# A change to a kernel

A Trainium2 kernel in Tile. Each change is traced through the code before it is run; then its result is given, and at the end why.

## The inputs

The reference program's inputs, by name, type and shape:

~~~text
x: float32 [128, 64, 128]
ctx_1024: float32 [128, 64, 128]
L0_attn_Wq: float32 [128, 1024]
L0_attn_bq: float32 [1024]
L0_attn_Wk: float32 [128, 1024]
L0_attn_bk: float32 [1024]
L0_attn_Wv: float32 [128, 1024]
L0_attn_bv: float32 [1024]
L0_attn_Wproj: float32 [1024, 128]
L0_attn_bproj: float32 [128]
L0_attn_wq_feat: float32 [64, 32]
L0_attn_wk_feat: float32 [64, 32]
L0_xattn_Wq: float32 [128, 128]
L0_xattn_bq: float32 [128]
L0_xattn_Wk: float32 [128, 128]
L0_xattn_bk: float32 [128]
L0_xattn_Wv: float32 [128, 128]
L0_xattn_bv: float32 [128]
L0_xattn_Wo: float32 [128, 128]
L0_xattn_bo: float32 [128]
L0_ffn_W_fc: float32 [512, 128]
L0_ffn_ln_w: float32 [512]
L0_ffn_ln_b: float32 [512]
L0_ffn_W_proj: float32 [128, 512]
~~~

## The kernel

This version passes the check below.

~~~python
from contextlib import ExitStack
import concourse.bass as bass
import concourse.tile as tile
from concourse import mybir
from concourse.masks import make_identity
from concourse._compat import with_exitstack
FP = mybir.dt.float32
FR = mybir.dt.float32r
BF = mybir.dt.bfloat16
AF = mybir.ActivationFunctionType
ALU = mybir.AluOpType
AX = mybir.AxisListType
PSUM = bass.MemoryType.PSUM
DRAM = bass.MemoryType.DRAM
P = 128
S = 64
GT = 4
GN = GT * P
NB = GN // S
H1, DH, F = 16, 64, 32
H2, HD = 16, 8
NC1 = H1 * F // P
NC2 = H2 // 2
FF = 512
NFC = FF // P
LN_EPS = 1e-5
D_EPS = 1e-6
Q_EPS = 1e-6
Q_ROLES = (0, 1, 2, 0, 1, 0)
K_ROLES = (0, 0, 0, 1, 1, 2)
R2 = 16 * len(Q_ROLES)
@with_exitstack
def decoder_block(
    ctx: ExitStack, tc: tile.TileContext, x, cx, xTd, cTd,
    a_wqT, a_bq, a_wkT, a_bk, a_wvT, a_bv, a_wp, a_bp, a_fq, a_fk,
    c_wqT, c_bq, c_wkT, c_bk, c_wvT, c_bv, c_woT, c_bo,
    f_w1T, f_lw, f_lb, f_w2T, out,
):
    nc = tc.nc
    B, S_, D = x.shape
    assert S_ == S and D == P and (B * S) % GN == 0
    NG = B * S // GN
    xf = x.rearrange("b s d -> (b s) d").rearrange("(g t p) d -> g p t d", t=GT, p=P)
    xs = x.rearrange("(g b) s d -> g s b d", b=NB)
    of = out.rearrange("b s d -> (b s) d").rearrange("(g t p) d -> g p t d", t=GT, p=P)
    cst = ctx.enter_context(tc.tile_pool(name="cst", bufs=1))
    ps2 = ctx.enter_context(tc.tile_pool(name="ps2", bufs=2, space=PSUM))
    ps1 = ctx.enter_context(tc.tile_pool(name="ps1", bufs=4, space=PSUM))
    dr = ctx.enter_context(tc.tile_pool(name="dr", bufs=2, space=DRAM))
    dr1 = ctx.enter_context(tc.tile_pool(name="dr1", bufs=1, space=DRAM))
    x2d = dr1.tile([NG, P, GT, D], FP, name="x2d")
    def two():
        return ps2.tile([P, 2, 512], FP, tag="two", name="two")
    def one():
        return ps1.tile([P, 512], FP, tag="one", name="one")
    ident = cst.tile([P, P], FP, name="ident")
    make_identity(nc, ident)
    mhalf = cst.tile([P, GT], FP, name="mhalf")
    nc.gpsimd.memset(mhalf, -0.5)
    selw = cst.tile([P, 256], FR, name="selw")
    nc.vector.memset(selw.bitcast(FP), 0.0)
    nc.vector.memset(selw[:, 127:128].bitcast(FP), 1.0)
    hmask = cst.tile([P, NC1, H1], FP, name="hmask")
    nc.gpsimd.memset(hmask, 0.0)
    for c in range(NC1):
        for j in range(4):
            nc.gpsimd.memset(hmask[32 * j : 32 * j + 32, c, 4 * c + j : 4 * c + j + 1], 1.0)
    mlo = cst.tile([P, 1], FP, name="mlo")
    nc.vector.memset(mlo, 0.0)
    nc.vector.memset(mlo[32:64, :], -1.0)
    nc.vector.memset(mlo[96:128, :], -1.0)
    hm2 = cst.tile([P, 2], FP, name="hm2")
    vbd = cst.tile([P, NB, H2, HD + 1], FP, name="vbd")
    nc.vector.memset(vbd, 0.0)
    for hh in range(2):
        vv = vbd.rearrange("p b (c hh) e -> p b c hh e", hh=2)[64 * hh : 64 * hh + 64, :, :, hh, HD : HD + 1]
        nc.vector.memset(vv, 1.0)
    NK = 2
    kbds = [cst.tile([P, NC2, 2, 2, S], BF, name=f"kbd{i}") for i in range(NK)]
    di4 = cst.tile([P, GT, 4, 32], FP, name="di4")
    nc.vector.memset(di4, 0.0)
    for r in (0, 2):
        nc.vector.memset(di4[:, :, r, H1 : H1 + 1], 1.0)
    wqh = cst.tile([P, H1 * F], FR, name="wqh")
    wql = cst.tile([P, H1 * F], FR, name="wql")
    wkh = cst.tile([P, H1 * F], FR, name="wkh")
    wkl = cst.tile([P, H1 * F], FR, name="wkl")
    bqk = cst.tile([P, NC1], FP, name="bqk")
    U = cst.tile([P, H1, D], FP, name="U")
    WB = cst.tile([P, D], FR, name="WB")
    E = cst.tile([P, NC1, P], FR, name="E")
    cwqh = cst.tile([P, P], FR, name="cwqh")
    cwql = cst.tile([P, P], FR, name="cwql")
    cwkh = cst.tile([P, P], FR, name="cwkh")
    cwkl = cst.tile([P, P], FR, name="cwkl")
    cwvT = cst.tile([P, 2, NC2, HD], FP, name="cwvT")
    cwoT = cst.tile([P, P], FP, name="cwoT")
    cbq = cst.tile([P, 1], FP, name="cbq")
    cbk = cst.tile([P, 1], FP, name="cbk")
    bo_bc = cst.tile([P, D], FP, name="bo_bc")
    w1T = cst.tile([P, FF], FR, name="w1T")
    w2T = cst.tile([P, NFC, D], FP, name="w2T")
    cb_bc = cst.tile([P, D], FP, name="cb_bc")
    ns_bc = cst.tile([P, D], FP, name="ns_bc")
    def bcast_rows(v, n):
        return v.rearrange("(o n) -> o n", o=1).to_broadcast([P, n])
    NP = H1 // 2
    with tc.tile_pool(name="prep", bufs=1) as pp:
        wT = {}
        for nm, src in (("k", a_wkT), ("q", a_wqT), ("v", a_wvT)):
            wT[nm] = pp.tile([P, NP, D], FP, name=f"wT{nm}")
        fbd = {}
        for nm, f in (("k", a_fk), ("q", a_fq)):
            t = pp.tile([P, 2 * F], FP, name=f"fbd{nm}")
            nc.vector.memset(t, 0.0)
            nc.scalar.dma_start(out=t[0:64, 0:F], in_=f)
            nc.scalar.dma_start(out=t[64:128, F : 2 * F], in_=f)
            fbd[nm] = t
        for nm, src in (("k", a_wkT), ("q", a_wqT), ("v", a_wvT)):
            nc.sync.dma_start(out=wT[nm], in_=src.rearrange("(n p) d -> p n d", p=P))
        wp = pp.tile([P, NP, D], FP, name="wp")
        nc.scalar.dma_start(out=wp, in_=a_wp.rearrange("(n p) e -> p n e", p=P))
        bcol = {}
        for nm, bsrc in (("q", a_bq), ("k", a_bk), ("v", a_bv)):
            t = pp.tile([P, NP], FP, name=f"bcol{nm}")
            nc.gpsimd.dma_start(out=t, in_=bsrc.rearrange("(n p) -> p n", p=P))
            bcol[nm] = t
        bp1 = pp.tile([1, D], FP, name="bp1")
        nc.gpsimd.dma_start(out=bp1, in_=a_bp.rearrange("(o n) -> o n", o=1))
        cw = {}
        for nm, w in (("q", c_wqT), ("k", c_wkT), ("v", c_wvT)):
            t = pp.tile([P, P], FP, name=f"cw{nm}")
            nc.scalar.dma_start(out=t, in_=w)
            cw[nm] = t
        nc.scalar.dma_start(out=cwoT, in_=c_woT)
        nc.gpsimd.dma_start(out=cbq, in_=c_bq.rearrange("(p o) -> p o", o=1))
        nc.gpsimd.dma_start(out=cbk, in_=c_bk.rearrange("(p o) -> p o", o=1))
        cbv = pp.tile([P, 1], FP, name="cbv")
        nc.gpsimd.dma_start(out=cbv, in_=c_bv.rearrange("(p o) -> p o", o=1))
        bo_in = pp.tile([P, D], FP, name="bo_in")
        nc.gpsimd.dma_start(out=bo_in, in_=bcast_rows(c_bo, D))
        w1 = pp.tile([P, FF], FP, name="w1")
        w2 = pp.tile([P, NFC, D], FP, name="w2")
        nc.scalar.dma_start(out=w1, in_=f_w1T)
        nc.scalar.dma_start(out=w2, in_=f_w2T.rearrange("(c p) e -> p c e", p=P))
        lw = pp.tile([P, NFC], FP, name="lw")
        lb = pp.tile([P, NFC], FP, name="lb")
        nc.gpsimd.dma_start(out=lw, in_=f_lw.rearrange("(c p) -> p c", p=P))
        nc.gpsimd.dma_start(out=lb, in_=f_lb.rearrange("(c p) -> p c", p=P))
        ones = pp.tile([P, P], FP, name="ones")
        nc.vector.memset(ones, 1.0)
        def parts(h, l, src):
            nc.scalar.copy(h, src)
            nc.vector.tensor_tensor(l, src, h, ALU.subtract)
        for nm, h, l in (("k", wkh, wkl), ("q", wqh, wql)):
            ps = one()
            for n in range(NP):
                nc.tensor.matmul(ps[:, n * 64 : n * 64 + 64], lhsT=wT[nm][:, n, :], rhs=fbd[nm], start=True, stop=True)
            parts(h, l, ps)
        ps = one()
        for n in range(NP):
            for i, nm in enumerate("qk"):
                nc.tensor.matmul(ps[64 * (n % 2) : 64 * (n % 2) + 64, n // 2 : n // 2 + 1], lhsT=fbd[nm],
                                 rhs=bcol[nm][:, n : n + 1], start=(i == 0), stop=(i == 1))
        nc.vector.tensor_copy(bqk, ps[:, 0:NC1])
        hm4 = pp.tile([P, NC1, 4, 32], FP, name="hm4")
        nc.vector.memset(hm4, 0.0)
        nc.vector.tensor_copy(hm4[:, :, 0:2, 0:H1], hmask[:, :, None, :].to_broadcast([P, NC1, 2, H1]))
        ps = one()
        for c in range(NC1):
            nc.tensor.transpose(ps[:, c * P : c * P + P], hm4[:, c].rearrange("p r h -> p (r h)"), ident)
        nc.vector.tensor_copy(E.rearrange("h c p -> h (c p)"), ps)
        kfull = pp.tile([P, H2], FP, name="kfull")
        nc.gpsimd.memset(kfull, 1.0)
        nc.gpsimd.affine_select(out=kfull, in_=kfull, compare_op=ALU.is_ge, fill=0.0, base=0,
                                pattern=[[-HD, H2]], channel_multiplier=1)
        nc.gpsimd.affine_select(out=kfull, in_=kfull, compare_op=ALU.is_ge, fill=0.0, base=HD - 1,
                                pattern=[[HD, H2]], channel_multiplier=-1)
        nc.vector.tensor_reduce(hm2, kfull.rearrange("p (j h) -> p h j", h=2), AX.X, ALU.add)
        par = pp.tile([P, 2], FP, name="par")
        nc.vector.tensor_reduce(par, ident.rearrange("p (j h) -> p h j", h=2), AX.X, ALU.add)
        for kbd in kbds:
            kv = kbd.rearrange("p c b h k -> p (c b) h k")
            for h in range(2):
                nc.vector.tensor_copy(kv[R2 : R2 + 4, :, h, :],
                                      par[R2 : R2 + 4, h : h + 1, None].to_broadcast([4, 2 * NC2, S]))
        for n0 in range(0, NP, 4):
            ps = two()
            for n in range(n0, n0 + 4):
                for hh in range(2):
                    r = slice(64 * hh, 64 * hh + 64)
                    nc.tensor.matmul(ps[:, hh, (n - n0) * P : (n - n0 + 1) * P], lhsT=wT["v"][r, n, :], rhs=wp[r, n, :],
                                     start=True, stop=True)
            nc.scalar.copy(
                U.rearrange("d (n hh) e -> d n hh e", hh=2)[:, n0 : n0 + 4, :, :],
                ps.rearrange("d hh (n e) -> d n hh e", n=4),
            )
        bsel = pp.tile([P, NP, 4, 32], FP, name="bsel")
        nc.vector.memset(bsel, 0.0)
        for n in range(NP):
            for hh in range(2):
                nc.vector.memset(bsel[64 * hh : 64 * hh + 64, n, :, 2 * n + hh : 2 * n + hh + 1], -D_EPS)
        for r in (0, 2):
            nc.vector.memset(bsel[:, :, r, H1 : H1 + 1], 1.0)
        b1row = pp.tile([1, 4, 32], FP, name="b1row")
        nc.vector.memset(b1row, 0.0)
        for r in (0, 2):
            nc.vector.memset(b1row[:, r, H1 : H1 + 1], 1.0)
        bselv = bsel.rearrange("p n r h -> p n (r h)")
        nc.vector.tensor_tensor(bselv, bselv, bcol["v"][:, :, None].to_broadcast([P, NP, P]), ALU.mult)
        ps = one()
        for n in range(NP):
            nc.tensor.matmul(ps[:, 0:D], lhsT=bselv[:, n, :], rhs=wp[:, n, :], start=(n == 0), stop=False)
        nc.tensor.matmul(ps[:, 0:D], lhsT=b1row.rearrange("p r h -> p (r h)"), rhs=bp1, start=False, stop=True)
        wbh = pp.tile([P, D], FR, name="wbh")
        nc.scalar.copy(wbh, ps[:, 0:D])
        nhalf = pp.tile([P, 1], FP, name="nhalf")
        nc.vector.memset(nhalf, 0.0)
        nc.vector.memset(nhalf[64:128, :], -1.0)
        nc.vector.scalar_tensor_tensor(WB, wbh, nhalf, ps[:, 0:D], ALU.mult, ALU.add)
        parts(cwkh, cwkl, cw["k"])
        parts(cwqh, cwql, cw["q"])
        nc.vector.tensor_copy(cwvT, cw["v"].rearrange("p (c hh e) -> p hh c e", hh=2, e=HD))
        cbv_bc = pp.tile([P, P], FP, name="cbv_bc")
        nc.vector.tensor_scalar(cbv_bc, ones, cbv, None, ALU.mult)
        ps = one()
        nc.tensor.matmul(ps[:, 0:D], lhsT=cbv_bc, rhs=cwoT, start=True, stop=True)
        nc.vector.tensor_add(bo_bc, ps[:, 0:D], bo_in)
        def ternary(t, wf, tag):
            s = pp.tile([P, 1], FP, name=f"s{tag}")
            nc.vector.tensor_reduce(s, wf, AX.X, ALU.add, apply_absolute_value=True)
            ps = one()
            nc.tensor.matmul(ps[:, 0:1], lhsT=ones, rhs=s, start=True, stop=True)
            gam = pp.tile([P, 1], FP, name=f"gam{tag}")
            nc.vector.tensor_scalar(gam, ps[:, 0:1], 1.0 / (P * FF), Q_EPS, ALU.mult, ALU.add)
            hi = pp.tile([P, 1], FP, name=f"hi{tag}")
            lo = pp.tile([P, 1], FP, name=f"lo{tag}")
            nc.vector.tensor_scalar(hi, gam, 0.5, None, ALU.mult)
            nc.vector.tensor_scalar(lo, gam, -0.5, None, ALU.mult)
            neg = pp.tile([P, FF], FP, name=f"neg{tag}")
            nc.vector.tensor_scalar(neg, wf, lo, None, ALU.is_lt)
            nc.vector.scalar_tensor_tensor(t, wf, hi, neg, ALU.is_gt, ALU.subtract)
        ternary(w1T, w1, "1")
        w2p = pp.tile([P, NFC, D], FP, name="w2p")
        ternary(w2p.rearrange("p c d -> p (c d)"), w2.rearrange("p c d -> p (c d)"), "2")
        lb_bc = pp.tile([P, NFC, P], FP, name="lb_bc")
        nc.vector.tensor_copy(lb_bc, lb[:, :, None].to_broadcast([P, NFC, P]))
        for c in range(NFC):
            nc.vector.tensor_scalar(w2T[:, c, :], w2p[:, c, :], lw[:, c : c + 1], None, ALU.mult)
        ps = one()
        for c in range(NFC):
            nc.tensor.matmul(ps[:, 0:D], lhsT=lb_bc[:, c, :], rhs=w2p[:, c, :], start=(c == 0), stop=(c == NFC - 1))
        nc.vector.tensor_copy(cb_bc, ps[:, 0:D])
        ps = one()
        for c in range(NFC):
            nc.tensor.matmul(ps[:, 0:D], lhsT=ones, rhs=w2T[:, c, :], start=(c == 0), stop=(c == NFC - 1))
        nc.vector.tensor_scalar(ns_bc, ps[:, 0:D], -1.0, None, ALU.mult)
    st = ctx.enter_context(tc.tile_pool(name="st", bufs=3))
    def rstd_of(mv):
        v = st.tile([P, GT], FP, tag="veps", name="veps")
        nc.gpsimd.tensor_scalar(v, mv[:, :, 1], LN_EPS, 0.0, ALU.add, ALU.add)
        r = st.tile([P, GT], FP, tag="rstd", name="rstd")
        nc.gpsimd.tensor_tensor(r, v, mhalf, ALU.pow)
        return r
    def stats(mv, t, src):
        s = st.tile([P, 6], FP, tag="bns", name="bns")
        nc.vector.bn_stats(s, src)
        nc.vector.bn_aggr(mv[:, t, :], s)
    def normalize(dst, src, mv, r, t):
        nc.gpsimd.tensor_scalar(dst, src, mv[:, t, 0:1], r[:, t : t + 1], ALU.subtract, ALU.mult)
    def hi_pool(h, src):
        nc.gpsimd.tensor_scalar(h, src, 1.0, 0.0, ALU.mult, ALU.add)
    def lo_pool(l, src, h):
        nc.gpsimd.tensor_tensor(l, src, h, ALU.subtract)
    def product3(ps, lh, ll, rh, rl, start=True, stop=True):
        nc.tensor.matmul(ps, lhsT=lh, rhs=rh, start=start, stop=False)
        nc.tensor.matmul(ps, lhsT=lh, rhs=rl, start=False, stop=False)
        nc.tensor.matmul(ps, lhsT=ll, rhs=rh, start=False, stop=stop)
    with tc.tile_pool(name="l2", bufs=2) as l2, tc.tile_pool(name="g1", bufs=1) as g1, \
            tc.tile_pool(name="t2", bufs=2) as t2, tc.tile_pool(name="big", bufs=3) as big:
        loaded = {}
        def load(g):
            n = slice(g * GN, g * GN + GN)
            xT = g1.tile([P, GN], FP, tag="xT", name="xT")
            nc.sync.dma_start(out=xT, in_=xTd[:, n])
            xd = g1.tile([P, NB, D], FP, tag="xd", name="xd")
            for r in range(2):
                nc.sync.dma_start(out=xd[64 * r : 64 * r + 64], in_=xs[g])
            cT = l2.tile([P, GN], FP, tag="cT", name="cT")
            nc.sync.dma_start(out=cT, in_=cTd[:, n])
            xg = l2.tile([P, GT, D], FP, tag="xg", name="xg")
            nc.sync.dma_start(out=xg, in_=xf[g])
            yield 0.30
            xTh = g1.tile([P, GN], FR, tag="xTh", name="xTh")
            xTl = g1.tile([P, GN], FR, tag="xTl", name="xTl")
            hi_pool(xTh, xT)
            lo_pool(xTl, xT, xTh)
            yield 0.7
            xdh = g1.tile([P, NB, D], FR, tag="xdh", name="xdh")
            xdl = g1.tile([P, NB, D], FR, tag="xdl", name="xdl")
            for k in range(2):
                r = slice(4 * k, 4 * k + 4)
                hi_pool(xdh[:, r], xd[:, r])
                lo_pool(xdl[:, r], xd[:, r], xdh[:, r])
            loaded[g] = (xTh, xTl, xdh, xdl, xg, cT)
        def attn(g, res):
            xTh, xTl, xdh, xdl, xg, cT = loaded.pop(g)
            A = big.tile([P, NB, H1 * F], FR, tag="big", name="A")
            for t in range(GT):
                n = slice(t * P, t * P + P)
                ps = one()
                product3(ps, xTh[:, n], xTl[:, n], wkh, wkl)
                kp = t2.tile([P, H1 * F], FP, tag="tmp", name="kp")
                nc.scalar.activation(kp, ps, AF.Exp)
                kh = t2.tile([P, H1 * F], FR, tag="kh", name="kh")
                nc.scalar.activation(kh, ps, AF.Exp)
                kl = t2.tile([P, H1 * F], FR, tag="kl", name="kl")
                nc.vector.tensor_tensor(kl, kp, kh, ALU.subtract)
                for b in range(2):
                    for i, k in enumerate((kh, kl)):
                        nc.sync.dma_start(out=A[64 * i : 64 * i + 64, 2 * t + b, :].bitcast(FP),
                                          in_=k[64 * b : 64 * b + 64, :].bitcast(FP))
                yield 0.02 * (t + 1)
            qp = g1.tile([P, NC1, GN], FP, tag="qp", name="qp")
            for c in range(NC1):
                ps = one()
                n = slice(c * P, c * P + P)
                product3(ps, wqh[:, n], wql[:, n], xTh, xTl)
                nc.scalar.activation(qp[:, c, :], ps, AF.Exp, bias=bqk[:, c : c + 1])
                yield 0.1 + 0.02 * c
            ps = one()
            for b in range(NB):
                nc.tensor.matmul(ps, lhsT=selw[:, 127 - b : 255 - b], rhs=A[:, b, :], start=(b == 0), stop=(b == NB - 1))
            ks8 = t2.tile([P, H1 * F], FP, tag="tmp", name="ks8")
            nc.scalar.copy(ks8[0:NB, :], ps[0:NB, :])
            yield 0.23
            gT = big.tile([P, H1, NB, F], FP, tag="big", name="gT")
            for t in range(GT):
                gps = two()
                for b in range(2):
                    nc.tensor.matmul(gps[:, b, :], lhsT=xdh[:, 2 * t + b, :], rhs=A[:, 2 * t + b, :], start=True, stop=False)
                    nc.tensor.matmul(gps[:, b, :], lhsT=xdl[:, 2 * t + b, :], rhs=A[:, 2 * t + b, :], start=False, stop=True)
                nc.scalar.copy(gT[:, :, 2 * t : 2 * t + 2, :].rearrange("p h b f -> p b h f"),
                               gps.rearrange("p b (h f) -> p b h f", f=F))
                yield 0.26 + 0.03 * t
            ps = one()
            for c in range(NC1):
                nc.tensor.transpose(ps[:, c * NB : c * NB + NB], ks8[0:NB, c * P : c * P + P], ident[0:NB, 0:NB])
            kblk = g1.tile([P, NC1, NB, H1], FP, tag="kblk", name="kblk")
            nc.vector.tensor_tensor(
                kblk, hmask[:, :, None, :].to_broadcast([P, NC1, NB, H1]),
                ps[:, 0 : NC1 * NB].rearrange("p (c b) -> p c b", b=NB)[:, :, :, None].to_broadcast([P, NC1, NB, H1]),
                ALU.mult)
            yield 0.37
            cTh = g1.tile([P, GN], FR, tag="cTh", name="cTh")
            cTl = g1.tile([P, GN], FR, tag="cTl", name="cTl")
            hi_pool(cTh, cT)
            lo_pool(cTl, cT, cTh)
            M = big.tile([P, 2, H1, D], FP, tag="big", name="M")
            for k in range(2):
                for h0 in (0, 8):
                    mps = two()
                    for i in range(8):
                        h = h0 + i
                        nc.tensor.matmul(mps[:, i // 4, (i % 4) * D : (i % 4) * D + D],
                                         lhsT=gT[:, h, 4 * k : 4 * k + 4, :].rearrange("p b f -> p (b f)"),
                                         rhs=U[:, h, :], start=True, stop=True)
                        if i % 4 == 3:
                            yield 0.38 + 0.055 * (2 * k + h0 / 8 + i / 8)
                    nc.scalar.copy(M[:, k, h0 : h0 + 8, :].rearrange("p h e -> p (h e)"), mps.rearrange("p a n -> p (a n)"))
            m = big.tile([P, 4, 2, NC1, D], FP, tag="big", name="m")
            for j in range(4):
                for b in range(4):
                    nc.sync.dma_start(
                        out=m[32 * j : 32 * j + 32, b].rearrange("p k c e -> p (k c) e"),
                        in_=M.rearrange("p k (c j) e -> p (k c) j e", j=4)[32 * b : 32 * b + 32, :, j, :])
            yield 0.61
            ps = one()
            for t in range(GT):
                for c in range(NC1):
                    nc.tensor.matmul(ps[:, t * 2 * H1 : (t + 1) * 2 * H1], lhsT=qp[:, c, t * P : t * P + P],
                                     rhs=kblk[:, c, 2 * t : 2 * t + 2, :], start=(c == 0), stop=(c == NC1 - 1))
                if t == 1:
                    yield 0.66
            dd = t2.tile([P, GT, H1], FP, tag="dd", name="dd")
            for b in range(2):
                r = slice(64 * b, 64 * b + 64)
                nc.vector.tensor_scalar(dd[r], ps[r, 0 : GT * 2 * H1].rearrange("p (t b h) -> p t b h", b=2, h=H1)[:, :, b, :],
                                        D_EPS, None, ALU.add)
            nc.vector.reciprocal(dd, dd)
            nc.vector.tensor_copy(di4[:, :, :, 0:H1], dd[:, :, None, :].to_broadcast([P, GT, 4, H1]))
            yield 0.73
            ps = one()
            for t in range(GT):
                nc.tensor.transpose(ps[:, t * P : t * P + P], di4[:, t].rearrange("p r h -> p (r h)"), ident)
            dh = g1.tile([P, GN], FR, tag="dh", name="dh")
            nc.scalar.copy(dh, ps)
            dT = g1.tile([P, GN], FR, tag="dT", name="dT")
            nc.vector.scalar_tensor_tensor(dT, dh, mlo, ps, ALU.mult, ALU.add)
            yield 0.75
            for c in range(NC1):
                ps = one()
                nc.tensor.matmul(ps, lhsT=E[:, c, :], rhs=dT, start=True, stop=True)
                nc.vector.tensor_tensor(qp[:, c, :], qp[:, c, :], ps, ALU.mult)
                if c % 2:
                    yield 0.77
            x1 = l2.tile([P, GT, D], FP, tag="x1", name="x1")
            mv = st.tile([P, GT, 2], FP, tag="mv1", name="mv1")
            for t in range(GT):
                yps = one()
                nc.tensor.matmul(yps[:, 0:D], lhsT=dT[:, t * P : t * P + P], rhs=WB, start=True, stop=False)
                for c in range(NC1):
                    for b in range(2):
                        q = 2 * t + b
                        nc.tensor.matmul(yps[64 * b : 64 * b + 64, 0:D], lhsT=qp[:, c, 64 * q : 64 * q + 64],
                                         rhs=m[:, q % 4, q // 4, c, :], start=False, stop=(c == NC1 - 1))
                nc.vector.tensor_tensor(x1[:, t, :], yps[:, 0:D], xg[:, t, :], ALU.add)
                stats(mv, t, x1[:, t, :])
                yield 0.80 + 0.05 * t
            rs = rstd_of(mv)
            for t in range(GT):
                normalize(x1[:, t, :], x1[:, t, :], mv, rs, t)
            res[g] = (x1, cT, cTh, cTl)
        def pieces(ps, bias, roles, rep):
            pc = t2.tile([P, 3, GN], BF, tag="pc", name="pc")
            nc.scalar.activation(pc[:, 0, :], ps, AF.Identity, bias=bias)
            r = t2.tile([P, GN], FP, tag="tmp", name="pr")
            nc.vector.scalar_tensor_tensor(r, ps, bias, pc[:, 0, :], ALU.add, ALU.subtract)
            hi_pool(pc[:, 1, :], r)
            lo_pool(pc[:, 2, :], r, pc[:, 1, :])
            d = dr.tile([3, P, GN], BF, tag="pcd", name="pcd")
            nc.sync.dma_start(out=d.rearrange("r p n -> p r n"), in_=pc)
            for i, k in enumerate(roles):
                nc.sync.dma_start(out=rep[16 * i : 16 * i + 16], in_=d[k].rearrange("(c e) n -> e c n", e=16))
        def cross(g, x1, cT, cTh, cTl):
            krep = g1.tile([P, NC2, GN], BF, tag="krep", name="krep")
            qrep = g1.tile([P, NC2, GN], BF, tag="qrep", name="qrep")
            ps = one()
            product3(ps, cwkh, cwkl, cTh, cTl)
            pieces(ps, cbk, K_ROLES, krep)
            yield 0.04
            ps = one()
            for t in range(GT):
                nc.tensor.matmul(ps[:, t * P : t * P + P], lhsT=cT[:, t * P : t * P + P],
                                 rhs=cwvT.rearrange("p hh c e -> p (hh c e)"), start=True, stop=True)
            v5 = ps.rearrange("p (t hh c e) -> p t hh c e", t=GT, hh=2, e=HD)
            o6 = vbd.rearrange("p (t b) (c hh) e -> p t b c hh e", b=2, hh=2)
            for b in range(2):
                for hh in range(2):
                    nc.vector.tensor_copy(o6[64 * hh : 64 * hh + 64, :, b, :, hh, 0:HD], v5[64 * b : 64 * b + 64, :, hh])
            yield 0.08
            ps = one()
            for t in range(GT):
                nc.tensor.transpose(ps[:, t * P : t * P + P], x1[:, t, :], ident)
            x1h = g1.tile([P, GN], FR, tag="x1h", name="x1h")
            x1l = g1.tile([P, GN], FR, tag="x1l", name="x1l")
            nc.scalar.copy(x1h, ps)
            nc.vector.tensor_tensor(x1l, ps, x1h, ALU.subtract)
            xb = g1.tile([P, GT, D], FP, tag="xb", name="xb")
            nc.gpsimd.tensor_tensor(xb, x1, bo_bc[:, None, :].to_broadcast([P, GT, D]), ALU.add)
            yield 0.11
            ps = one()
            product3(ps, cwqh, cwql, x1h, x1l)
            pieces(ps, cbq, Q_ROLES, qrep)
            yield 0.28
            mx = t2.tile([P, NC2, NB], FP, tag="mx", name="mx")
            for t in range(GT):
                qbd = t2.tile([P, NC2, 2, 2, S], BF, tag="qbd", name="qbd")
                for h in range(2):
                    nc.vector.tensor_scalar(qbd[0:R2, :, :, h, :],
                                            qrep[0:R2, :, t * P : t * P + P].rearrange("p c (b k) -> p c b k", k=S),
                                            hm2[0:R2, h : h + 1], None, ALU.mult)
                sps = two()
                for b in range(2):
                    n = slice(t * P + 64 * b, t * P + 64 * b + 64)
                    for c in range(NC2):
                        nc.tensor.matmul(sps[:, b, c * S : c * S + S], lhsT=qbd[0:R2, c, b].rearrange("p h q -> p (h q)"),
                                         rhs=krep[0:R2, c, n], start=True, stop=True)
                nc.vector.tensor_reduce(mx[:, :, 2 * t : 2 * t + 2].rearrange("p c b -> p b c"),
                                        sps.rearrange("p b (c k) -> p b c k", k=S), AX.X, ALU.max)
                yield 0.32 + 0.04 * t
            ps = one()
            nc.tensor.transpose(ps[0:64, 0:P], mx.rearrange("p c b -> p (c b)"), ident)
            mn = t2.tile([64, 2, P], BF, tag="mn", name="mn")
            nc.scalar.activation(mn[:, 0, :], ps[0:64, 0:P], AF.Identity, scale=-1.0)
            nc.vector.scalar_tensor_tensor(mn[:, 1, :], ps[0:64, 0:P], -1.0, mn[:, 0, :], ALU.mult, ALU.subtract)
            md = dr.tile([64, 4, S], BF, tag="md", name="md")
            nc.sync.dma_start(out=md, in_=mn.rearrange("p r (h q) -> p (r h) q", q=S))
            nc.sync.dma_start(out=qrep[R2 : R2 + 4].rearrange("p c (b q) -> p (c b) q", q=S), in_=md.rearrange("n r q -> r n q"))
            mv = st.tile([P, GT, 2], FP, tag="mv2", name="mv2")
            x2 = l2.tile([P, GT, D], FP, tag="x2", name="x2")
            def keys(t):
                kbd = kbds[t % NK]
                for h in range(2):
                    nc.vector.tensor_scalar(kbd[0:R2, :, :, h, :],
                                            krep[0:R2, :, t * P : t * P + P].rearrange("p c (b k) -> p c b k", k=S),
                                            hm2[0:R2, h : h + 1], None, ALU.mult)
                return kbd
            kb = {0: keys(0)}
            yield 0.58
            pts = {}
            cps = None
            for t in range(GT + 1):
                if t < GT:
                    kbd = kb.pop(t)
                    sps = two()
                    for b in range(2):
                        n = slice(t * P + 64 * b, t * P + 64 * b + 64)
                        for c in range(NC2):
                            nc.tensor.matmul(sps[:, b, c * S : c * S + S],
                                             lhsT=kbd[0 : R2 + 4, c, b].rearrange("p h k -> p (h k)"),
                                             rhs=qrep[0 : R2 + 4, c, n], start=True, stop=True)
                    pt = t2.tile([P, 2, NC2, S], FP, tag="pt", name="pt")
                    nc.scalar.activation(pt.rearrange("p b c q -> p (b c q)"), sps.rearrange("p b n -> p (b n)"),
                                         AF.Exp, scale=HD ** -0.5)
                    pts[t] = pt
                    if t + 1 < GT:
                        kb[t + 1] = keys(t + 1)
                    yield 0.62 + 0.08 * t
                if t:
                    u = t - 1
                    pt = pts.pop(u)
                    if u % 2 == 0:
                        cps = one()
                    for c in range(NC2):
                        for b in range(2):
                            o = (u % 2) * H2 * (HD + 1) + 2 * c * (HD + 1)
                            nc.tensor.matmul(cps[64 * b : 64 * b + 64, o : o + 2 * (HD + 1)], lhsT=pt[:, b, c, :],
                                             rhs=vbd[:, 2 * u + b, 2 * c : 2 * c + 2, :].rearrange("p h e -> p (h e)"),
                                             start=True, stop=True)
                    yield 0.66 + 0.08 * t
                    if u % 2:
                        c4 = cps[:, 0 : 2 * H2 * (HD + 1)].rearrange("p (t h e) -> p t h e", t=2, h=H2)
                        rs = t2.tile([P, 2, H2], FP, tag="rs", name="rs")
                        nc.vector.reciprocal(rs, c4[:, :, :, HD])
                        cn = t2.tile([P, 2, H2, HD], FP, tag="cn", name="cn")
                        nc.vector.tensor_tensor(cn, c4[:, :, :, 0:HD], rs[:, :, :, None].to_broadcast([P, 2, H2, HD]), ALU.mult)
                        yield 0.68 + 0.08 * t
                        ps = one()
                        for i in range(2):
                            nc.tensor.transpose(ps[:, i * P : i * P + P], cn[:, i].rearrange("p h e -> p (h e)"), ident)
                        cnT = t2.tile([P, 2, P], FP, tag="cnT", name="cnT")
                        nc.scalar.copy(cnT.rearrange("p i n -> p (i n)"), ps[:, 0 : 2 * P])
                        yield 0.7 + 0.08 * t
                        ps = one()
                        for i in range(2):
                            nc.tensor.matmul(ps[:, i * D : i * D + D], lhsT=cnT[:, i, :], rhs=cwoT, start=True, stop=True)
                        nc.vector.tensor_tensor(x2[:, u - 1 : u + 1, :], ps[:, 0 : 2 * D].rearrange("p (i e) -> p i e", i=2),
                                                xb[:, u - 1 : u + 1, :], ALU.add)
                        for i in range(2):
                            stats(mv, u - 1 + i, x2[:, u - 1 + i, :])
            rs = rstd_of(mv)
            for t in range(GT):
                normalize(x2[:, t, :], x2[:, t, :], mv, rs, t)
            nc.sync.dma_start(out=x2d[g], in_=x2)
        def run_all(gens):
            steps = [(0.0, i, s) for i, s in enumerate(gens)]
            while steps:
                steps.sort(key=lambda e: e[:2])
                _, i, s = steps.pop(0)
                w = next(s, None)
                if w is not None:
                    steps.append((w, i, s))
        done = {}
        run_all([load(0)])
        for g in range(NG + 1):
            gens = []
            if g:
                gens.append(cross(g - 1, *done.pop(g - 1)))
            if g < NG:
                gens.append(attn(g, done))
            if g + 1 < NG:
                gens.append(load(g + 1))
            run_all(gens)
    with tc.tile_pool(name="fg", bufs=2) as fg, tc.tile_pool(name="fl", bufs=3) as fl, tc.tile_pool(name="ft", bufs=3) as ft:
        xin = {}
        def ffn_load(g):
            if g < NG:
                t = fl.tile([P, GT, D], FP, tag="x2g", name="x2g")
                nc.sync.dma_start(out=t, in_=x2d[g])
                xin[g] = t
        def ffn_in(g):
            x2g = xin.pop(g)
            ps = one()
            for t in range(GT):
                nc.tensor.transpose(ps[:, t * P : t * P + P], x2g[:, t, :], ident)
            x2h = fg.tile([P, GN], FR, tag="x2h", name="x2h")
            x2l = fg.tile([P, GN], FR, tag="x2l", name="x2l")
            nc.scalar.copy(x2h, ps)
            nc.vector.tensor_tensor(x2l, ps, x2h, ALU.subtract)
            xb = fg.tile([P, GT, D], FP, tag="xb3", name="xb3")
            nc.gpsimd.tensor_tensor(xb, x2g, cb_bc[:, None, :].to_broadcast([P, GT, D]), ALU.add)
            gl = fg.tile([P, GT, FF], FP, tag="gl", name="gl")
            mv = st.tile([P, GT, 2], FP, tag="mv3", name="mv3")
            for t in range(GT):
                n = slice(t * P, t * P + P)
                ps = one()
                nc.tensor.matmul(ps, lhsT=x2h[:, n], rhs=w1T, start=True, stop=False)
                nc.tensor.matmul(ps, lhsT=x2l[:, n], rhs=w1T, start=False, stop=True)
                nc.scalar.activation(gl[:, t, :], ps, AF.Gelu)
                stats(mv, t, gl[:, t, :])
            return g, xb, gl, mv
        def ffn_out(g, xb, gl, mv):
            rs = rstd_of(mv)
            mr = st.tile([P, GT], FP, tag="mr", name="mr")
            nc.gpsimd.tensor_tensor(mr, mv[:, :, 0], rs, ALU.mult)
            r3 = fg.tile([P, GT, D], FP, tag="r3", name="r3")
            mvo = st.tile([P, GT, 2], FP, tag="mv4", name="mv4")
            for t in range(GT):
                nc.vector.scalar_tensor_tensor(xb[:, t, :], ns_bc, mr[:, t : t + 1], xb[:, t, :], ALU.mult, ALU.add)
                ps = one()
                for c in range(NFC):
                    nc.tensor.transpose(ps[:, c * P : c * P + P], gl[:, t, c * P : c * P + P], ident)
                gT = ft.tile([P, NFC, P], FP, tag="fgT", name="fgT")
                nc.scalar.copy(gT.rearrange("p c n -> p (c n)"), ps)
                ps = one()
                for c in range(NFC):
                    nc.tensor.matmul(ps[:, 0:D], lhsT=gT[:, c, :], rhs=w2T[:, c, :], start=(c == 0), stop=(c == NFC - 1))
                nc.vector.scalar_tensor_tensor(r3[:, t, :], ps[:, 0:D], rs[:, t : t + 1], xb[:, t, :], ALU.mult, ALU.add)
                stats(mvo, t, r3[:, t, :])
            rs = rstd_of(mvo)
            y = fg.tile([P, GT, D], FP, tag="y", name="y")
            for t in range(GT):
                normalize(y[:, t, :], r3[:, t, :], mvo, rs, t)
            nc.sync.dma_start(out=of[g], in_=y)
        ffn_load(0)
        ffn_load(1)
        pend = None
        for g in range(NG):
            ffn_load(g + 2)
            cur = ffn_in(g)
            if pend is not None:
                ffn_out(*pend)
            pend = cur
        ffn_out(*pend)
_INS = [('x', 0), ('ctx_1024', 0), ('x', 2), ('ctx_1024', 2),
        ('L0_attn_Wq', 1), ('L0_attn_bq', 0), ('L0_attn_Wk', 1), ('L0_attn_bk', 0), ('L0_attn_Wv', 1), ('L0_attn_bv', 0),
        ('L0_attn_Wproj', 0), ('L0_attn_bproj', 0), ('L0_attn_wq_feat', 0), ('L0_attn_wk_feat', 0),
        ('L0_xattn_Wq', 1), ('L0_xattn_bq', 0), ('L0_xattn_Wk', 1), ('L0_xattn_bk', 0), ('L0_xattn_Wv', 1),
        ('L0_xattn_bv', 0), ('L0_xattn_Wo', 1), ('L0_xattn_bo', 0),
        ('L0_ffn_W_fc', 1), ('L0_ffn_ln_w', 0), ('L0_ffn_ln_b', 0), ('L0_ffn_W_proj', 1)]
_OUTS = [((128, 64, 128), 'float32')]
def kernel(**inputs):
    import numpy as _np
    import concourse.bacc as _bacc
    import concourse.tile as _tile
    from concourse import mybir as _mybir
    from concourse.bass_utils import run_bass_kernel_spmd as _run
    nc = _bacc.Bacc("TRN2", target_bir_lowering=False, num_devices=1)
    arrays, args = {}, []
    for name, tr in _INS:
        a = _np.asarray(inputs[name])
        if tr == 2:
            a = a.reshape(-1, a.shape[-1])
        a = _np.ascontiguousarray(a.T if tr else a)
        nm = f"in_{name}{'_T' if tr else ''}_dram"
        arrays[nm] = a
        args.append(nc.dram_tensor(nm, a.shape, _mybir.dt.from_np(a.dtype), kind="ExternalInput").ap())
    for i, (shape, dtype) in enumerate(_OUTS):
        dt = _mybir.dt.from_np(_np.dtype(dtype))
        args.append(nc.dram_tensor(f"out_{i}_dram", shape, dt, kind="ExternalOutput").ap())
    with _tile.TileContext(nc) as tc:
        decoder_block(tc, *args)
    r = _run(nc, [arrays], core_ids=[0])
    got = tuple(r.results[0][f"out_{i}_dram"] for i in range(len(_OUTS)))
    return got[0]
~~~

## The check

Each version is built for the chip and then run in the instruction-level simulator with its race detector on. The run must end, and the outputs must be finite and agree with the reference within bounds. A version can fail by a data race, a semaphore race, a deadlock, NaN or inf, wrong values, a read of memory that it has not written, or a refusal by the build. The simulator fills memory that was never written with NaN and refuses most reads of bytes that still belong to an earlier tile. Tile gives a tile its slot at its first write; tiles of one tag take their slots in the order in which the code first writes them, while other ready work may be reordered; a deadlock over slots is found when the kernel is built.

## Change 1, to the kernel above

~~~diff
--- before.py
+++ after.py
@@ -26,9 +26,9 @@
 LN_EPS = 1e-5
 D_EPS = 1e-6
 Q_EPS = 1e-6
-Q_ROLES = (0, 1, 2, 0, 1, 0)
-K_ROLES = (0, 0, 0, 1, 1, 2)
-R2 = 16 * len(Q_ROLES)
+Q_ROLES = ((0, 3, 0, True), (3, 2, 0, True), (5, 1, 0, True))
+K_ROLES = ((0, 3, 0, False), (3, 2, 1, False), (5, 1, 2, False))
+R2 = 16 * 6
 @with_exitstack
 def decoder_block(
     ctx: ExitStack, tc: tile.TileContext, x, cx, xTd, cTd,
@@ -267,7 +267,7 @@
         nc.vector.bn_stats(s, src)
         nc.vector.bn_aggr(mv[:, t, :], s)
     def normalize(dst, src, mv, r, t):
-        nc.gpsimd.tensor_scalar(dst, src, mv[:, t, 0:1], r[:, t : t + 1], ALU.subtract, ALU.mult)
+        nc.vector.tensor_scalar(dst, src, mv[:, t, 0:1], r[:, t : t + 1], ALU.subtract, ALU.mult)
     def hi_pool(h, src):
         nc.gpsimd.tensor_scalar(h, src, 1.0, 0.0, ALU.mult, ALU.add)
     def lo_pool(l, src, h):
@@ -283,9 +283,6 @@
             n = slice(g * GN, g * GN + GN)
             xT = g1.tile([P, GN], FP, tag="xT", name="xT")
             nc.sync.dma_start(out=xT, in_=xTd[:, n])
-            xd = g1.tile([P, NB, D], FP, tag="xd", name="xd")
-            for r in range(2):
-                nc.sync.dma_start(out=xd[64 * r : 64 * r + 64], in_=xs[g])
             cT = l2.tile([P, GN], FP, tag="cT", name="cT")
             nc.sync.dma_start(out=cT, in_=cTd[:, n])
             xg = l2.tile([P, GT, D], FP, tag="xg", name="xg")
@@ -300,8 +297,11 @@
             xdl = g1.tile([P, NB, D], FR, tag="xdl", name="xdl")
             for k in range(2):
                 r = slice(4 * k, 4 * k + 4)
-                hi_pool(xdh[:, r], xd[:, r])
-                lo_pool(xdl[:, r], xd[:, r], xdh[:, r])
+                xd = g1.tile([P, 4, D], FP, tag="xd", name="xd")
+                for i in range(2):
+                    nc.sync.dma_start(out=xd[64 * i : 64 * i + 64], in_=xs[g, :, r])
+                hi_pool(xdh[:, r], xd)
+                lo_pool(xdl[:, r], xd, xdh[:, r])
             loaded[g] = (xTh, xTl, xdh, xdl, xg, cT)
         def attn(g, res):
             xTh, xTl, xdh, xdl, xg, cT = loaded.pop(g)
@@ -312,14 +312,16 @@
                 product3(ps, xTh[:, n], xTl[:, n], wkh, wkl)
                 kp = t2.tile([P, H1 * F], FP, tag="tmp", name="kp")
                 nc.scalar.activation(kp, ps, AF.Exp)
-                kh = t2.tile([P, H1 * F], FR, tag="kh", name="kh")
-                nc.scalar.activation(kh, ps, AF.Exp)
-                kl = t2.tile([P, H1 * F], FR, tag="kl", name="kl")
-                nc.vector.tensor_tensor(kl, kp, kh, ALU.subtract)
-                for b in range(2):
-                    for i, k in enumerate((kh, kl)):
-                        nc.sync.dma_start(out=A[64 * i : 64 * i + 64, 2 * t + b, :].bitcast(FP),
-                                          in_=k[64 * b : 64 * b + 64, :].bitcast(FP))
+                if t % 2 == 0:
+                    khl = t2.tile([P, 2, 2, H1 * F], FR, tag="khl", name="khl")
+                nc.scalar.activation(khl[:, 0, t % 2, :], ps, AF.Exp)
+                nc.vector.tensor_tensor(khl[:, 1, t % 2, :], kp, khl[:, 0, t % 2, :], ALU.subtract)
+                if t % 2:
+                    for b in range(2):
+                        for i in range(2):
+                            nc.sync.dma_start(
+                                out=A.rearrange("p (t b) n -> p t b n", b=2)[64 * i : 64 * i + 64, t - 1 : t + 1, b, :].bitcast(FP),
+                                in_=khl[64 * b : 64 * b + 64, i, :, :].bitcast(FP))
                 yield 0.02 * (t + 1)
             qp = g1.tile([P, NC1, GN], FP, tag="qp", name="qp")
             for c in range(NC1):
@@ -352,10 +354,6 @@
                 ps[:, 0 : NC1 * NB].rearrange("p (c b) -> p c b", b=NB)[:, :, :, None].to_broadcast([P, NC1, NB, H1]),
                 ALU.mult)
             yield 0.37
-            cTh = g1.tile([P, GN], FR, tag="cTh", name="cTh")
-            cTl = g1.tile([P, GN], FR, tag="cTl", name="cTl")
-            hi_pool(cTh, cT)
-            lo_pool(cTl, cT, cTh)
             M = big.tile([P, 2, H1, D], FP, tag="big", name="M")
             for k in range(2):
                 for h0 in (0, 8):
@@ -393,7 +391,7 @@
             ps = one()
             for t in range(GT):
                 nc.tensor.transpose(ps[:, t * P : t * P + P], di4[:, t].rearrange("p r h -> p (r h)"), ident)
-            dh = g1.tile([P, GN], FR, tag="dh", name="dh")
+            dh = g1.tile([P, GN], FR, tag="sph", name="dh")
             nc.scalar.copy(dh, ps)
             dT = g1.tile([P, GN], FR, tag="dT", name="dT")
             nc.vector.scalar_tensor_tensor(dT, dh, mlo, ps, ALU.mult, ALU.add)
@@ -420,7 +418,7 @@
             rs = rstd_of(mv)
             for t in range(GT):
                 normalize(x1[:, t, :], x1[:, t, :], mv, rs, t)
-            res[g] = (x1, cT, cTh, cTl)
+            res[g] = (x1, cT)
         def pieces(ps, bias, roles, rep):
             pc = t2.tile([P, 3, GN], BF, tag="pc", name="pc")
             nc.scalar.activation(pc[:, 0, :], ps, AF.Identity, bias=bias)
@@ -430,11 +428,16 @@
             lo_pool(pc[:, 2, :], r, pc[:, 1, :])
             d = dr.tile([3, P, GN], BF, tag="pcd", name="pcd")
             nc.sync.dma_start(out=d.rearrange("r p n -> p r n"), in_=pc)
-            for i, k in enumerate(roles):
-                nc.sync.dma_start(out=rep[16 * i : 16 * i + 16], in_=d[k].rearrange("(c e) n -> e c n", e=16))
-        def cross(g, x1, cT, cTh, cTl):
+            for i, n, k, each in roles:
+                src = d[k : k + n] if each else d[k : k + 1].to_broadcast([n, P, GN])
+                nc.sync.dma_start(out=rep[16 * i : 16 * (i + n)], in_=src.rearrange("r (e c) n -> r e (c n)", c=NC2))
+        def cross(g, x1, cT):
             krep = g1.tile([P, NC2, GN], BF, tag="krep", name="krep")
             qrep = g1.tile([P, NC2, GN], BF, tag="qrep", name="qrep")
+            cTh = g1.tile([P, GN], FR, tag="sph", name="cTh")
+            cTl = g1.tile([P, GN], FR, tag="spl", name="cTl")
+            hi_pool(cTh, cT)
+            lo_pool(cTl, cT, cTh)
             ps = one()
             product3(ps, cwkh, cwkl, cTh, cTl)
             pieces(ps, cbk, K_ROLES, krep)
@@ -452,8 +455,8 @@
             ps = one()
             for t in range(GT):
                 nc.tensor.transpose(ps[:, t * P : t * P + P], x1[:, t, :], ident)
-            x1h = g1.tile([P, GN], FR, tag="x1h", name="x1h")
-            x1l = g1.tile([P, GN], FR, tag="x1l", name="x1l")
+            x1h = g1.tile([P, GN], FR, tag="sph", name="x1h")
+            x1l = g1.tile([P, GN], FR, tag="spl", name="x1l")
             nc.scalar.copy(x1h, ps)
             nc.vector.tensor_tensor(x1l, ps, x1h, ALU.subtract)
             xb = g1.tile([P, GT, D], FP, tag="xb", name="xb")
@@ -636,7 +639,7 @@
 _INS = [('x', 0), ('ctx_1024', 0), ('x', 2), ('ctx_1024', 2),
         ('L0_attn_Wq', 1), ('L0_attn_bq', 0), ('L0_attn_Wk', 1), ('L0_attn_bk', 0), ('L0_attn_Wv', 1), ('L0_attn_bv', 0),
         ('L0_attn_Wproj', 0), ('L0_attn_bproj', 0), ('L0_attn_wq_feat', 0), ('L0_attn_wk_feat', 0),
-        ('L0_xattn_Wq', 1), ('L0_xattn_bq', 0), ('L0_xattn_Wk', 1), ('L0_xattn_bk', 0), ('L0_xattn_Wv', 1),
+        ('L0_xattn_Wq', 3), ('L0_xattn_bq', 3), ('L0_xattn_Wk', 3), ('L0_xattn_bk', 3), ('L0_xattn_Wv', 1),
         ('L0_xattn_bv', 0), ('L0_xattn_Wo', 1), ('L0_xattn_bo', 0),
         ('L0_ffn_W_fc', 1), ('L0_ffn_ln_w', 0), ('L0_ffn_ln_b', 0), ('L0_ffn_W_proj', 1)]
 _OUTS = [((128, 64, 128), 'float32')]
@@ -652,6 +655,8 @@
         a = _np.asarray(inputs[name])
         if tr == 2:
             a = a.reshape(-1, a.shape[-1])
+        if tr == 3:
+            a = a.reshape(NC2, 2 * HD, -1).transpose(1, 0, 2).reshape(a.shape)
         a = _np.ascontiguousarray(a.T if tr else a)
         nm = f"in_{name}{'_T' if tr else ''}_dram"
         arrays[nm] = a
@@ -659,7 +664,7 @@
     for i, (shape, dtype) in enumerate(_OUTS):
         dt = _mybir.dt.from_np(_np.dtype(dtype))
         args.append(nc.dram_tensor(f"out_{i}_dram", shape, dt, kind="ExternalOutput").ap())
-    with _tile.TileContext(nc) as tc:
+    with _tile.TileContext(nc, schedule_with_timeline_sim=True) as tc:
         decoder_block(tc, *args)
     r = _run(nc, [arrays], core_ids=[0])
     got = tuple(r.results[0][f"out_{i}_dram"] for i in range(len(_OUTS)))
~~~

### Trace

1. The diff, hunk by hunk.
 - `Q_ROLES`, `K_ROLES` become tuples `(i, n, k, each)`; `R2 = 16 * 6` = 96.
 - `normalize` moves from GpSimd to VectorE.
 - `load`: `xd` shrinks from `[P, NB, D]` to `[P, 4, D]`, allocated twice per group in `g1`, with its DMAs after `yield 0.7`.
 - `attn`: `kh`/`kl` become one `khl` `[P, 2, 2, 512]` per two trips; the DMAs into `A` run on odd `t`.
 - `cTh`/`cTl` move from `attn` to `cross`; `dh`, `cTh`, `x1h` share tag `sph`, `cTl` and `x1l` share `spl`; `res[g]` loses two entries.
 - `pieces`: six replication DMAs become three, reading `d` rows as `(e c)`, with a broadcast for K.
 - `_INS`: `tr == 3` permutes cross Wq, bq, Wk, bk on the host.
 - `TileContext` gets `schedule_with_timeline_sim=True`.

2. Roles. Q: `(0,3,0,True)` fills blocks 0,1,2 with pieces 0,1,2; `(3,2,0,True)` fills 3,4 with 0,1; `(5,1,0,True)` fills 5 with 0. That is the old (0,1,2,0,1,0). K with `each` False: blocks 0-2 get piece 0, 3-4 get 1, 5 gets 2, the old (0,0,0,1,1,2). Partitions written are 0:48, 48:80, 80:96. Together they cover `0:R2`, and rows 96:100 of `qrep` still come from `md`.

3. Does the host permutation match the new row reading? `a.reshape(8, 16, -1).transpose(1, 0, 2)` moves old row 16c+e to 8e+c. Old row 17 (c=1, e=1) goes to 9; old row 127 (c=7, e=15) goes to 127. The `(e c)` split with c=8 reads row 8e+c into partition e, column block c, which previously held old row 16c+e. Both weights are permuted on output rows before `.T`. Biases become (8,16,1), then (16,8,1), then (128,), and `.T` on one dimension changes nothing. `c_wvT` and `c_woT` are left alone, and the V path never uses this order. `hm2` selects by e//8, still the head parity. Values agree.

4. Are the replication DMA shapes legal? For i=0 the destination is `rep[0:48]`, `[48, 8, 512]`, 196,608 elements. The source is `d[0:3]` viewed `[3, 16, 4096]`, also 196,608. For K the source has step 0 over 3. Ranks are equal but dims differ; the old DMAs had equal dims. In flat order, destination partition 16r+e, offset 512c+n matches source (r, e, 512c+n) exactly. The printed code does not show whether the builder demands equal dims or equal counts. The destination itself leads with one partition step over 48 rows, so the Trainium skill's DMA page warning about later dims stepping partitions does not bite on the written pattern. Each destination byte is named once; only the source repeats, which that page allows. The runs are 8 KiB contiguous. This is a residual build risk rather than a shown fault.

5. Who writes `d` before these reads? `out=d.rearrange("r p n -> p r n"), in_=pc` writes all three pieces, and the reads are views of the same DRAM tile, so Tile puts the completion wait between them. A zero step names a subset of written bytes. That wait closes the ordering.

6. `normalize` on VectorE: fp32 SBUF source and destination, and two `[P,1]` scalars of one dtype, fp32. In place, `x1[:, t, :]` is both source and destination at identical addresses. Could a two-port mode damage it? Each element is read and written at its own offset; the port hazard concerns shifted overlap. `mv` from VectorE and `r` from GpSimd are tracked tiles. The order is subtract then multiply, as before.

7. `xd`: k=0 takes columns 0:4, `xs[g, :, 0:4]` is `[64, 4, 128]`; both halves 0:64 and 64:128 are written, then read by `hi_pool` and `lo_pool`. k=1 takes 4:8. With one slot, the second tile's first DMA waits for the first tile's GpSimd reads. Those need `xdh`/`xdl` slots. In `load(g+1)` they are written after 0.7, while the last reads by `gps` matmuls in `attn(g)` come around 0.32 to 0.35. The earlier readers do not depend on the new `xd`, so no cycle forms.

8. `khl`: t=0 allocates and writes `[:,0,0]` and `[:,1,0]`; t=1 writes `[:,0,1]` and `[:,1,1]`, then four DMAs. For b=1, i=0: source partitions 64:128, `khl[64:128, 0]`, `[64, 2, 512]`; destination partitions 0:64 of `A`, blocks 2t+b = 1 and 3. For i=1 it is partitions 64:128, the low part. t=2 takes a second tile, and t=3 sends blocks 4 to 7. All eight blocks and 128 partitions of `A` are written before `selw` and `gps` matmuls read them. The next group's t=0 waits for the first tile's DMAs, whose `A` slot was already granted. The Python name survives the yield inside the generator.

9. Tag `big`: `A` is now first written at t=1 instead of t=0, still ahead of `gT`, `M`, `m`. Three slots: A, gT, M, then m takes A's after the `gps` and `selw` reads. The next A takes gT's, whose reads end with the `mps` matmuls. Order is unchanged.

10. Tags `sph`/`spl`, one slot each. In one `run_all`, `cross(g-1)` goes first: `cTh`/`cTl` at 0.0, read by `product3` before 0.04; `x1h`/`x1l` after 0.08, read before the yield of 0.28; `dh` in `attn(g)` after 0.73, read at once by the `dT` instruction. Then comes the next run's `cTh`. Is any holder read after its successor is written in code order? None is. For g=0 only `dh` exists; for g=16 only the `cross` pair. The chain always moves forward.

11. `cT` has two slots. `load(g+2)` writes its DMA before the V matmul of `cross(g)` in code order. That V matmul needs only `cT(g)`, `cwvT` and a `one` slot, none behind the new DMA's tile. `cTh` now reads `cT(g)` in `cross` at 0.0, earlier than the V matmul, so it lengthens nothing.

12. Space per partition: `khl` 2 × 8 KiB replaces 8 KiB, +8; `xd` -2 KiB; five 2 KiB tags become two, -6 KiB. Net zero. PSUM pools are untouched at 4 + 4 banks.

13. Timeline scheduling changes the choice among ready instructions; tile dependencies and per-tag order still rule. Whether the keyword exists cannot be judged from the printed lines.

14. Forecast. No ordering, coverage or value fault appears. The riskiest new access is the replication DMA of `[3, 16, 4096]` into `[48, 8, 512]`; equal counts, matching flat order and the permuted weight rows close its values, leaving a builder shape refusal as the main doubt. A pass is expected.

Verdict before the run: it passes the check (chance of passing: 79 in 100).

### Result

The version passed the check.

## Why change 1 passed

A near version deadlocked:

~~~text
DeadlockException: Deadlock detected!
Tile cT_745 (needed by I-746, InstDMACopy from kernel.py::290) is waiting for a slot of tag 'cT' (without tag= or offset=, a tile's tag is its name) of pool 'l2' (bufs=2); all of that tag's slots are held by cT_380, cT_414.
If the tiles on a line above must be live at the same time, raise bufs= for their tag or give some of them another tag.
  line 662, in kernel: with _tile.TileContext(nc, linearize=True) as tc:
~~~

From that version to this one (the hunks that bear on the fault; 10 others are left out):

~~~diff
--- before.py
+++ after.py
@@ -284,7 +284,4 @@
             xT = g1.tile([P, GN], FP, tag="xT", name="xT")
             nc.sync.dma_start(out=xT, in_=xTd[:, n])
-            xd = g1.tile([P, NB, D], FP, tag="xd", name="xd")
-            for r in range(2):
-                nc.sync.dma_start(out=xd[64 * r : 64 * r + 64], in_=xs[g])
             cT = l2.tile([P, GN], FP, tag="cT", name="cT")
             nc.sync.dma_start(out=cT, in_=cTd[:, n])
@@ -431,9 +429,14 @@
             d = dr.tile([3, P, GN], BF, tag="pcd", name="pcd")
             nc.sync.dma_start(out=d.rearrange("r p n -> p r n"), in_=pc)
-            for i, k in enumerate(roles):
-                nc.sync.dma_start(out=rep[16 * i : 16 * i + 16], in_=d[k].rearrange("(c e) n -> e c n", e=16))
-        def cross(g, x1, cT, cTh, cTl):
+            for i, n, k, each in roles:
+                src = d[k : k + n] if each else d[k : k + 1].to_broadcast([n, P, GN])
+                nc.sync.dma_start(out=rep[16 * i : 16 * (i + n)], in_=src.rearrange("r (e c) n -> r e (c n)", c=NC2))
+        def cross(g, x1, cT):
             krep = g1.tile([P, NC2, GN], BF, tag="krep", name="krep")
             qrep = g1.tile([P, NC2, GN], BF, tag="qrep", name="qrep")
+            cTh = g1.tile([P, GN], FR, tag="sph", name="cTh")
+            cTl = g1.tile([P, GN], FR, tag="spl", name="cTl")
+            hi_pool(cTh, cT)
+            lo_pool(cTl, cT, cTh)
             ps = one()
             product3(ps, cwkh, cwkl, cTh, cTl)
@@ -660,5 +665,5 @@
         dt = _mybir.dt.from_np(_np.dtype(dtype))
         args.append(nc.dram_tensor(f"out_{i}_dram", shape, dt, kind="ExternalOutput").ap())
-    with _tile.TileContext(nc, linearize=True) as tc:
+    with _tile.TileContext(nc, schedule_with_timeline_sim=True) as tc:
         decoder_block(tc, *args)
     r = _run(nc, [arrays], core_ids=[0])
~~~

The weakest place is the two-slot tag `cT` in pool `l2`. At g = 1, `run_all` steps `cross(0)` to its `yield 0.04`, then `attn(1)`, then `load(2)`, which first writes the third `cT`. The first is still needed: `cross(0)` reads it in the V matmul, `lhsT=cT[:, t * P : t * P + P]`, coded after that yield.

The near version, built with `linearize=True`, stopped exactly there: `cT_745`, needed by a DMA copy, waits while `cT_380` and `cT_414` hold both slots. Likely these are the tiles of `load(2)`, `load(0)` and `load(1)`; the message names no reader. Kept in code order, the DMA precedes the V matmul that would free its slot.

This version builds with `schedule_with_timeline_sim=True` and no `linearize`. Ready work may pass the waiting DMA, so the V matmul, which needs only the old `cT`, `cwvT` and a `one` slot, runs and frees the slot. The original kernel, with plain `_tile.TileContext(nc)`, was protected the same way. Moving `hi_pool(cTh, cT)` into `cross` does not remove the late read; the new body with `linearize=True` is not run, likely the same deadlock.

The deciding rule comes from the check's text: slots are given at first write, in code order within a tag, while other ready work may be reordered.

On a chip. No chip run of this version is shown, and a pass in the simulator leaves that open.

The trace in hindsight. The forecast was right. Step 11 decided it: it saw that `load(g+2)` writes `cT` before the V matmul of `cross(g)` in code order, and that the matmul needs nothing behind that DMA. It left unsaid that this helps only when the matmul may overtake the DMA; step 13 gives the scheduling rule without joining it to `cT`. The recounted space change is zero: +8 KiB for `khl`, -2 KiB for `xd`, -6 KiB for five tags become two. The pass settles two doubts that rested on unseen builder behaviour: in step 4 the `[3, 16, 4096]` source into a `[48, 8, 512]` destination is accepted, and in step 13 the keyword exists.

To carry over. When a change alters how a Tile context orders instructions, check each tag whose next tile is first written, in code order, before the last read of the tile whose slot it needs. Such code builds only if that read may be scheduled ahead of the waiting write.
